# A change to a kernel

A Trainium2 kernel in raw Bass. Each change is traced through the code before it is run; then its result is given, and at the end why.

## The inputs

From the reference program:

~~~python
kernel_name = 'mk_lm_tower_d1_tok_ids256_r4_9adb26'
~~~

The reference program's inputs, by name, type and shape:

~~~text
x: int32 [32, 256]
L0_tok_a_n: float32 [50257, 64]
L0_tok_b_n: float32 [50257, 64]
L0_tok_rule_transform: float32 [100, 64, 64]
L0_tok_token_rules: int32 [50257]
L0_tok_proj_w: float32 [64, 64]
L0_tok_proj_b: float32 [64]
L0_attn_w_qkv: float32 [1536, 64]
L0_attn_w_out: float32 [64, 512]
L0_attn_b_out: float32 [64]
L0_ffn_Wg: float32 [64, 8]
L0_ffn_bg: float32 [8]
L0_ffn_W1: float32 [8, 64, 128]
L0_ffn_b1: float32 [8, 128]
L0_ffn_W2: float32 [8, 128, 64]
L0_ffn_b2: float32 [8, 64]
~~~

## The kernel

This version passes the check below. Parts that the changes do not touch are left out, as marked.

~~~python
from contextlib import ExitStack
import concourse.bass as bass
from concourse import mybir
from concourse.alu_op_type import AluOpType as ALU
F32, F16, BF16 = mybir.dt.float32, mybir.dt.float16, mybir.dt.bfloat16
I32, U32 = mybir.dt.int32, mybir.dt.uint32
ACT = mybir.ActivationFunctionType
AX = mybir.AxisListType
P = 128
EPS = 1e-5
PI = 3.141592653589793
ROUND = 12582912.0
RSQRT_SEED = 1597463007.0
NEWTON = 3
FAR = -1e30
class Steps:
    def __init__(self, eng, sem, base=0):
        self.eng, self.sem, self.base, self.n = eng, sem, base, 0
    def go(self, ins):
        ins.then_inc(self.sem, 1)
        self.n += 1
    def sync(self, alone=None):
        self.eng.wait_ge(self.sem, self.base + self.n)
        if alone is not None:
            self.eng.sem_inc(alone, 1)
    def then(self, ins, alone=None):
        self.go(ins)
        self.sync(alone)
def wait_past(eng, sem, value):
    if not isinstance(value, int) or value > 0:
        eng.wait_ge(sem, value)
def program(nc, x, tables, rule_transform, token_rules, proj_w, proj_b, w_qkv, w_out, b_out,
            wg, bg, w1, b1, w2, b2, out):
    B, S = x.shape
    V, NR = token_rules.shape[0], rule_transform.shape[0]
    D = proj_w.shape[0]
    H = w_qkv.shape[0] // (3 * D)
    E, _, HID = w1.shape
    T = B * S
    TPS = S // P
    NC = T // P
    W = 32
    SLOTS = T // W + NR
    SPT = P // W
    NG = SLOTS // SPT
    assert SLOTS % SPT == 0
    NPOS = SLOTS * W
    GB = 8
    NB_FULL, NB_REST = NG // GB, NG % GB
    NBATCH = NB_FULL + (NB_REST > 0)
    QB = GB * SPT
    SPG = 2
    TG = SPG * TPS
    NGRP = B // SPG
    GT = TG * P
    RB = 8
    CPB = 5
    with ExitStack() as ctx:
        def sb(name, shape, dt):
            return ctx.enter_context(nc.sbuf_tensor(name, shape, dt))
        def sem(name):
            return ctx.enter_context(nc.semaphore(name))
        bank = [ctx.enter_context(nc.psum_tensor(f"bank{i}", [P, 512], F32)) for i in range(8)]
        by_position = nc.dram_tensor("by_position", (NPOS, D), F32).ap()
# ... lines 65 to 70 left out
        before = sb("before", [P, P], BF16)
# ... lines 72 to 84 left out
        fold = sb("fold", [P, NR * D], F32)
# ... lines 86 to 98 left out
        start_a = sb("start_a", [P, NR], BF16)
        start_b = sb("start_b", [P, NR], BF16)
        ranked = sb("ranked", [P, CPB * NR], F32)
        pos_f = sb("pos_f", [P, NC], F32)
        pos_i = sb("pos_i", [P, NC], I32)
        pos_t = sb("pos_t", [P, NC], I32)
        pos_p = sb("pos_p", [P, NC], F32)
        pos_g = sb("pos_g", [P, NC], F32)
        id_f = sb("id_f", [P, NC], F32)
        NH = 4
        is_part = sb("is_part", [P, NH, P], F32)
        is_tile = sb("is_tile", [P, NH, NG], F32)
        spos_f = sb("spos_f", [P, NG], F32)
        spos_i = sb("spos_i", [P, NG], I32)
        col_i = sb("col_i", [P, 1], I32)
        col_j = sb("col_j", [P, 1], I32)
        col_n = sb("col_n", [P, 1], BF16)
        col_end = sb("col_end", [P, 1], F32)
        past = sb("past", [P, SLOTS], BF16)
        slot_f = sb("slot_f", [1, NBATCH * QB], F32)
        slot_at = sb("slot_at", [1, NBATCH * QB], I32)
        feats = sb("feats", [P, GB, D + 1], F32)
        feats_t = sb("feats_t", [P, GB * P], F32)
        mapped = sb("mapped", [W, QB * D], F32)
        h_all = sb("h_all", [P, NC, D], F32)
        wn = sb("wn", [D, 3 * H, D], F32)
        wc = sb("wc", [D, 2 * H, D], F32)
        wo = sb("wo", [D, H * D], F32)
        wo_t = sb("wo_t", [D, H, D], F32)
        wtmp = sb("wtmp", [P, 2 * H * D], F32)
        wkv_h = sb("wkv_h", [P, 2 * H * D], F16)
        wkv_l = sb("wkv_l", [P, 2 * H * D], F16)
        p_t = sb("p_t", [P, H // 2, P], F32)
        q_w = sb("q_w", [D, H, D], F32)
        fro = sb("fro", [D, 2 * H + E], F32)
        fro_all = sb("fro_all", [P, 2 * H + E], F32)
        fro_root = sb("fro_root", [P, 2 * H + E], F32)
        scale_up = sb("scale_up", [P, 2 * H + E], F32)
        scale_dn = sb("scale_dn", [P, 2 * H + E], F32)
        inv_c2 = sb("inv_c2", [P, 2 * H], F32)
# ... lines 139 to 170 left out
        NT = TG * (2 * H + 2)
# ... lines 172 to 212 left out
        cleared = sem("cleared")
# ... lines 214 to 226 left out
        nslots_ready, ends_done, past_ready, slots_done, slots_ready = (
            sem(n) for n in ("nslots_ready", "ends_done", "past_ready", "slots_done", "slots_ready"))
        sorted_ready, pos_ready = sem("sorted_ready"), sem("pos_ready")
        angle_steps, angles_ready, trig_ready = sem("angle_steps"), sem("angles_ready"), sem("trig_ready")
        rows_in = [sem(f"rows_in{i}") for i in range(NBATCH)]
        rows_arrived = sem("rows_arrived")
        feats_steps, feats_ready, feats_turned, feats_t_ready = (
            sem(n) for n in ("feats_steps", "feats_ready", "feats_turned", "feats_t_ready"))
        slots_mapped, mapped_ready, mapped_out = (
            sem(n) for n in ("slots_mapped", "mapped_ready", "mapped_out"))
        h_in = [sem(f"h_in{i}") for i in range(NGRP)]
        h_arrived = sem("h_arrived")
        ln1_steps, kvn_steps, ln2_steps, mask_steps, m_steps, h2_steps = (
            sem(n) for n in ("ln1_steps", "kvn_steps", "ln2_steps", "mask_steps", "m_steps", "h2_steps"))
        x1_turned, x1_t_ready, rs_steps = sem("x1_turned"), sem("x1_t_ready"), sem("rs_steps")
        kv_done, sq_ready, sums_ready = sem("kv_done"), sem("sq_ready"), sem("sums_ready")
        xs_ready, g_done, g_ready = sem("xs_ready"), sem("g_done"), sem("g_ready")
        t_done, t_ready, m_done, attn_done = sem("t_done"), sem("t_ready"), sem("m_done"), sem("attn_done")
        x2_turned, x2_t_ready = sem("x2_turned"), sem("x2_t_ready")
# ... lines 246 to 249 left out
        pe_waited, dve_waited, act_waited = sem("pe_waited"), sem("dve_waited"), sem("act_waited")
        LN_STEPS = 5 + 3
        KVN_STEPS = 2 + 1
        ANGLE_STEPS = 3
        RS_STEPS = 2 + 3 * NEWTON
        MASK_STEPS = 3 + 2 * TG + 3
        M_STEPS = 5
        H2_STEPS = 2
        halves = 2 * TG
        def cols_by(c):
            return c + 1 + c // 2 + 1
        def at_work(i):
            return tuple(0 <= g < NGRP for g in (i, i - 1, i - 2, i - 3, i + 1, i + 2))
        block = ctx.enter_context(nc.Block())
        @block.sync
        def _(sp):
            sp.dma_start(ids[:, :].rearrange("p (b s) -> p b s", s=TPS),
                         x.rearrange("b (p s) -> p b s", s=TPS)).then_inc(ids_in, 16)
            sp.dma_start(fold[0:D, :].rearrange("d (r e) -> d r e", e=D),
                         rule_transform.rearrange("r d e -> d r e")).then_inc(fold_in, 16)
            sp.dma_start(pwb[:, 0:D], proj_w).then_inc(fold_in, 16)
            sp.dma_start(pwb[:, D:D + 1], proj_b.rearrange("(d o) -> d o", o=1)).then_inc(fold_in, 16)
            sp.dma_start(wn[:, :, :], w_qkv.rearrange("(g e) d -> e g d", e=D)).then_inc(qkv_in, 16)
            sp.dma_start(wo[:, :], w_out).then_inc(wo_in, 16)
            for half in range(2):
                sp.dma_start(w1f[half * D:(half + 1) * D, :, :],
                             w1.rearrange("e d h -> d e h")).then_inc(w1_in, 16)
            sp.dma_start(w2f[:, :, :], w2.rearrange("e h d -> h e d")).then_inc(w2_in, 16)
            for half in range(2):
                sp.dma_start(wgf[half * D:(half + 1) * D, :], wg).then_inc(small_in, 16)
            sp.wait_ge(cleared, 3)
            sp.dma_start(b2f[E:2 * E, :], b2).then_inc(small_in, 16)
            sp.dma_start(b1t[:, :], b1).then_inc(small_in, 16)
            sp.dma_start(bg_all[:, :], bg.partition_broadcast(P)).then_inc(small_in, 16)
            sp.dma_start(bo_all[:, :], b_out.partition_broadcast(P)).then_inc(small_in, 16)
            posv = by_position[0:NB_FULL * QB * W, :].rearrange("(k q p) d -> k p q d", p=W, q=QB)
            with sp.Fori(0, NB_FULL) as k:
                sp.wait_ge(mapped_ready, k + 1)
                sp.dma_start(posv[k], mapped[:, :].rearrange("p (q d) -> p q d", d=D)).then_inc(mapped_out, 16)
            if NB_REST:
                sp.wait_ge(mapped_ready, NBATCH)
                sp.dma_start(by_position[NB_FULL * QB * W:NPOS, :].rearrange("(q p) d -> p q d", p=W),
                             mapped[:, 0:NB_REST * SPT * D].rearrange("p (q d) -> p q d", d=D)
                             ).then_inc(mapped_out, 16)
            outv = out.rearrange("(g q) (p s) d -> g p q (s d)", q=SPG, s=TPS)
            with sp.Fori(0, NGRP) as g:
                sp.wait_ge(out_ready, g + 1)
                sp.dma_start(outv[g], outb[:, :, :].rearrange("p (q s) d -> p q (s d)", s=TPS)
                             ).then_inc(out_sent, 16)
            sp.wait_ge(out_sent, 16 * NGRP)
        @block.gpsimd
        def _(pool):
            def triangle(c, t, base):
                c.then(pool.memset(t[:, :], 0.0))
                c.then(pool.affine_select(t[:, :], t[:, :], pattern=[[-1, P]], compare_op=ALU.is_ge,
                                          fill=1.0, base=base, channel_multiplier=1))
            def identity(c, t, off, diagonal):
                n = t.shape[1]
                c.then(pool.memset(t[:, :], off))
                c.then(pool.affine_select(t[:, :], t[:, :], pattern=[[-1, n]], compare_op=ALU.not_equal,
                                          fill=diagonal, base=0, channel_multiplier=1))
            def count(c, t, first=0):
                c.then(pool.iota(t[:, :], pattern=[[1, t.shape[1]]], base=first, channel_multiplier=0,
                                 allow_small_or_imprecise_dtypes=True))
# ... lines 314 to 317 left out
            assert c.n == CONST_FIRST
            pool.wait_ge(ids_in, 16)
            for t in range(NC):
                pool.indirect_dma_start(rules_i[:, t:t + 1], None, token_rules.rearrange("(v o) -> v o", o=1),
# ... lines 322 to 338 left out
            assert c.n == CONSTS
            pool.wait_ge(pos_p_ready, 1)
            for c in range(1, NC, 2):
                if c >= NH:
                    pool.wait_ge(cols_used, c - NH + 1)
                pool.tensor_scalar(is_part[:, c % NH, :], part_iota[:, :], pos_p[:, c:c + 1], None,
                                   ALU.is_equal).then_inc(parts_ready, 1)
            pool.wait_ge(sorted_ready, 1)
            pool.wait_ge(ranks_used, RANK_BANKS)
            for k in range(NBATCH):
                for t in range(k * GB, min(k * GB + GB, NG)):
                    pool.indirect_dma_start(rows[:, t * 2 * D:(t + 1) * 2 * D], None, tables,
                                            bass.IndirectOffsetOnAxis(ap=spos_i[:, t:t + 1], axis=0)
                                            ).then_inc(rows_in[k], 16)
                if k:
                    pool.wait_ge(rows_in[k - 1], 16 * GB)
                    pool.sem_inc(rows_arrived, 1)
            pool.wait_ge(rows_in[NBATCH - 1], 16 * (NG - (NBATCH - 1) * GB))
            pool.sem_inc(rows_arrived, 1)
            pool.wait_ge(mapped_out, 16 * NBATCH)
            pool.wait_ge(pos_ready, 1)
            for g in range(NGRP):
                for t in range(g * TG, (g + 1) * TG):
                    pool.indirect_dma_start(h_all[:, t, :], None, by_position,
                                            bass.IndirectOffsetOnAxis(ap=pos_i[:, t:t + 1], axis=0)
                                            ).then_inc(h_in[g], 16)
                if g:
                    pool.wait_ge(h_in[g - 1], 16 * TG)
                    pool.sem_inc(h_arrived, 1)
            pool.wait_ge(h_in[NGRP - 1], 16 * TG)
            pool.sem_inc(h_arrived, 1)
        @block.scalar
        def _(act):
            act.wait_ge(wc_done, 1)
            act.activation(wc[:, 0:H, :], bank[4][0:D, :].rearrange("p (h d) -> p h d", d=D), ACT.Copy).then_inc(wc_ready, 1)
            act.activation(wc[:, H:2 * H, :], bank[5][0:D, :].rearrange("p (h d) -> p h d", d=D), ACT.Copy).then_inc(wc_ready, 1)
            act.wait_ge(wot_done, 1)
            act.activation(wo_t[:, :, :], bank[7][0:D, :].rearrange("p (h d) -> p h d", d=D), ACT.Copy).then_inc(wot_ready, 1)
            act.wait_ge(fro_copied, 1)
            act.activation(fro_root[:, :], fro_all[:, :], ACT.Sqrt).then_inc(root_ready, 1)
            act.wait_ge(pq_done, 1)
            for i in range(2):
                act.activation(p_t[:, :, i * D:(i + 1) * D],
                               bank[2][:, 0:H // 2 * D].rearrange("p (h d) -> p h d", d=D), ACT.Copy).then_inc(pq_ready, 1)
            act.activation(q_w[:, :, :], bank[3][0:D, :].rearrange("p (h d) -> p h d", d=D), ACT.Copy,
                           scale=1.0 / S).then_inc(pq_ready, 1)
            with act.Fori(0, FOLD_LOOPS) as k:
                for j in range(4):
                    act.wait_ge(folded_done, 4 * k + j + 1)
                    act.activation(fold[0:D + 1, bass.ds(FOLD * (4 * k + j), FOLD)], bank[j][0:D + 1, 0:FOLD],
                                   ACT.Copy).then_inc(folded, 1)
            def trigs(k, tiles):
                lo, hi = trig[:, bass.ds(k * GB, tiles), 0, :], trig[:, bass.ds(k * GB, tiles), 1, :]
                act.wait_ge(angles_ready, k + 1)
                act.sem_inc(act_waited, 1)
                act.activation(lo, hi, ACT.Abs).then_inc(trig_ready, 1)
                act.wait_ge(trig_ready, 3 * k + 1)
                act.sem_inc(act_waited, 1)
                act.activation(hi, hi, ACT.Sin, scale=2 * PI / V).then_inc(trig_ready, 1)
                act.activation(lo, lo, ACT.Sin, scale=-2 * PI / V, bias=half_pi[:, 0:1]).then_inc(trig_ready, 1)
            def batch_evac(k, tiles):
                wait_past(act, slots_mapped, 4 * k)
                for j in range(2):
                    n = min(max(tiles - 4 * j, 0), 4)
                    if n:
                        act.wait_ge(feats_turned, 2 * k + j + 1)
                        act.activation(feats_t[0:D + 1, 4 * j * P:(4 * j + n) * P], bank[4 + j][0:D + 1, 0:n * P],
                                       ACT.Copy).then_inc(feats_t_ready, 1)
                wait_past(act, mapped_out, 16 * k)
                for j in range(4):
                    n = min(max(tiles * SPT - 8 * j, 0), 8)
                    if n:
                        act.wait_ge(slots_mapped, 4 * k + j + 1)
                        ins = act.activation(mapped[:, 8 * j * D:(8 * j + n) * D], bank[j][0:W, 0:n * D], ACT.Copy)
                ins.then_inc(mapped_ready, 1)
            trigs(0, GB)
            trigs(1, GB)
            batch_evac(0, GB)
            with act.Fori(1, NB_FULL - 1) as k:
                trigs(k + 1, GB)
                batch_evac(k, GB)
            if NB_REST:
                trigs(NB_FULL, NB_REST)
            batch_evac(NB_FULL - 1, GB)
            if NB_REST:
                batch_evac(NB_FULL, NB_REST)
            def x1_evac(g, par):
                act.wait_ge(x1_turned, g + 1)
                wait_past(act, attn_done, g - 1)
                act.activation(x1_t[par][:, :], bank[1][:, :].bitcast(F16)[:, 0:GT], ACT.Copy).then_inc(x1_t_ready, 1)
            def square(g, j):
                act.wait_ge(kv_done, halves * g + j + 1)
                wait_past(act, sums_ready, halves * g + j - 3)
                act.activation(sq[:, j % 4, :], bank[j % 2][:, :], ACT.Square).then_inc(sq_ready, 1)
            def g_evac(g):
                for s in range(SPG):
                    act.wait_ge(g_done, SPG * g + s + 1)
                    act.activation(g_sb[:, s, :], bank[2 + s][0:D, :], ACT.Copy).then_inc(g_ready, 1)
            def t_evac(g, s):
                wait_past(act, m_done, g)
                act.wait_ge(t_done, SPG * g + s + 1)
                act.activation(t_sb[:, :, s, :], bank[2 + s][:, 0:H // 2 * D].rearrange("p (h d) -> p h d", d=D),
                               ACT.Copy).then_inc(t_ready, 1)
            def x2_evac(g, par):
                act.wait_ge(x2_turned, g + 1)
                wait_past(act, w1_done, E * (g - 1))
                act.activation(x2_t[par][:, :], bank[7][:, :].bitcast(F16)[:, 0:GT], ACT.Copy).then_inc(x2_t_ready, 1)
            def mask_evac(g, par):
                act.wait_ge(mask_turned, g + 1)
                wait_past(act, back_done, g - 1)
                act.activation(mask_t[par][:, :], bank[7][0:2 * E, :].bitcast(BF16)[:, 0:GT], ACT.Copy
                               ).then_inc(mask_t_ready, 1)
            def gelu(g, e):
                act.wait_ge(w1_done, E * g + e + 1)
                wait_past(act, w2_done, E * g + e - 1)
                act.activation(hid[:, e % 2, :], bank[4 + e % 2][:, :], ACT.Gelu, bias=b1t[:, e:e + 1],
                               scale=scale_dn[:, 2 * H + e:2 * H + e + 1]).then_inc(gelu_ready, 1)
            def y_evac(g):
                act.wait_ge(w2_done, E * g + E)
                wait_past(act, back_done, g)
                act.activation(y_t[:, :], bank[6][0:D, :], ACT.Copy).then_inc(y_t_ready, 1)
            def step(i, par, att, mid, ffn, end, more, _):
                def squares(*js):
                    if att:
                        for j in js:
                            square(i, j)
                def gelus(*es):
                    if ffn:
                        for e in es:
                            gelu(i - 2, e)
                squares(0, 1)
                if ffn:
                    mask_evac(i - 2, par)
                if end:
                    gelu(i - 3, 7)
                squares(2, 3)
                if mid:
                    t_evac(i - 1, 0)
                if end:
                    y_evac(i - 3)
                squares(4)
                if mid:
                    t_evac(i - 1, 1)
                squares(5, 6, 7)
                gelus(0, 1, 2, 3, 4)
                if att:
                    g_evac(i)
                if mid:
                    x2_evac(i - 1, 1 - par)
                gelus(5)
                if more:
                    x1_evac(i + 1, 1 - par)
                gelus(6)
# ... lines 492 to 500 left out
        def _(pe):
            pe.wait_ge(const_first, CONST_FIRST)
            pe.wait_ge(cleared, 4)
            pe.wait_ge(qkv_in, 16)
            for i in range(2):
# ... lines 506 to 517 left out
            pe.wait_ge(fro_ready, 1)
            pe.matmul(bank[6][:, 0:2 * H + E], ones_f[0:D, :], fro[:, :], start=True, stop=True).then_inc(fro_done, 1)
            pe.wait_ge(wc_ready, 2)
            pe.wait_ge(wot_ready, 1)
# ... lines 522 to 531 left out
            for j in range(4):
                pe.matmul(bank[j][0:D + 1, 0:FOLD], pwb[:, :], fold[0:D, FOLD * j:FOLD * (j + 1)],
                          start=True, stop=True).then_inc(folded_done, 1)
            with pe.Fori(1, FOLD_LOOPS) as k:
                for j in range(4):
                    pe.wait_ge(folded, 4 * k + j - 3)
                    pe.matmul(bank[j][0:D + 1, 0:FOLD], pwb[:, :], fold[0:D, bass.ds(FOLD * (4 * k + j), FOLD)],
                              start=True, stop=True).then_inc(folded_done, 1)
            pe.wait_ge(counts_ready, 1)
            pe.wait_ge(folded, 4 * FOLD_LOOPS)
            pe.matmul(bank[0][:, 0:NR], ones_bf[:, :], run3[:, NC, :], start=True, stop=True)
            pe.matmul(bank[1][0:NR, 0:1], run3[:, NC, :], ones_bf[:, 0:1], start=True, stop=True).then_inc(totals_done, 1)
            pe.wait_ge(const_sort, CONST_SORT)
            pe.wait_ge(nslots_ready, 1)
            pe.matmul(bank[1][0:NR, 4:5], upto[0:NR, 0:NR], col_n[0:NR, :], start=True, stop=True).then_inc(ends_done, 1)
            pe.wait_ge(past_ready, 1)
            pe.matmul(bank[1][0:1, 0:SLOTS], ones_bf[0:NR, 0:1], past[0:NR, :], start=True, stop=True).then_inc(slots_done, 1)
            pe.wait_ge(starts_ready, 1)
            for k in range(RANK_BANKS):
                if k >= 4:
                    pe.wait_ge(ranks_used, k - 3)
                for c in range(k * CPB, min(k * CPB + CPB, NC)):
                    o = bank[2 + k % 4][:, (c % CPB) * NR:(c % CPB + 1) * NR]
                    pe.matmul(o, before[:, :], has3[:, c, :], start=True, stop=False)
                    pe.matmul(o, ones_bf[:, :], run3[:, c, :], start=False, stop=False)
                    pe.matmul(o, ones_bf[:, :], start_a[:, :], start=False, stop=False)
                    ins = pe.matmul(o, ones_bf[:, :], start_b[:, :], start=False, stop=True)
                ins.then_inc(ranks_done, 1)
            for c in range(NC):
                pe.wait_ge(cols_ready, cols_by(c))
                if c % 2:
                    pe.wait_ge(parts_ready, c // 2 + 1)
                pe.matmul(bank[6][:, 0:NG], is_part[:, c % NH, :], is_tile[:, c % NH, :],
                          start=(c == 0), stop=(c == NC - 1)).then_inc(cols_used, 1)
            def batch(k, tiles):
                pe.wait_ge(feats_ready, k + 1)
                for j in range(2):
                    for t in range(4 * j, min(4 * j + 4, tiles)):
                        ins = pe.transpose(bank[4 + j][0:D + 1, (t - 4 * j) * P:(t - 4 * j + 1) * P], feats[:, t, :],
                                           eye_f[:, :])
                    if 4 * j < tiles:
                        ins.then_inc(feats_turned, 1)
                for j in range(4):
                    n = min(max(tiles * SPT - 8 * j, 0), 8)
                    if j in (0, 2) and 2 * j < tiles:
                        pe.wait_ge(feats_t_ready, 2 * k + j // 2 + 1)
                    if n:
                        _, at = nc.values_load_multi_w_load_instructions(
                            slot_at[0:1, bass.ds(QB * k + 8 * j, 8)], engines=[mybir.EngineType.PE],
                            min_val=0, max_val=(NR - 1) * D,
                            skip_runtime_bounds_check_because="the least of it and the last rule's is stored")
                    for q in range(n):
                        s = 8 * j + q
                        ins = pe.matmul(bank[j][0:W, q * D:(q + 1) * D], feats_t[:, s * W:(s + 1) * W],
                                        fold[:, bass.ds(at[q], D)], start=True, stop=True)
                    if n:
                        ins.then_inc(slots_mapped, 1)
            pe.wait_ge(slots_ready, 1)
            pe.wait_ge(sorted_ready, 1)
            pe.wait_ge(ranks_used, RANK_BANKS)
            pe.wait_ge(cleared, 8)
            batch(0, GB)
            with pe.Fori(1, NB_FULL) as k:
                pe.wait_ge(mapped_ready, k)
                batch(k, GB)
            if NB_REST:
                pe.wait_ge(mapped_ready, NB_FULL)
                batch(NB_FULL, NB_REST)
            def x1_turn(g):
                pe.wait_ge(ln1_steps, LN_STEPS * (g + 1))
                wait_past(pe, sq_ready, halves * g)
                for t in range(TG):
                    ins = pe.transpose(bank[1][:, :].bitcast(F16)[:, t * P:(t + 1) * P],
                                       x1_16[:, t, :, :].rearrange("p a d -> p (a d)"), eye_16[:, :])
                ins.then_inc(x1_turned, 1)
            def kv(g, par, j):
                if j == 0:
                    pe.wait_ge(x1_t_ready, g + 1)
                wait_past(pe, sq_ready, halves * g + j - 1)
                cols = slice(j % 2 * H * D, (j % 2 + 1) * H * D)
                lhs = x1_t[par][:, j // 2 * P:(j // 2 + 1) * P]
                pe.matmul(bank[j % 2][:, :], lhs, wkv_h[:, cols], start=True, stop=False)
                pe.matmul(bank[j % 2][:, :], lhs, wkv_l[:, cols], start=False, stop=True).then_inc(kv_done, 1)
            def gram(g, par):
                wait_past(pe, m_steps, M_STEPS * g)
# ... lines 617 to 631 left out
            def p_times(g):
                pe.wait_ge(t_ready, SPG * (g + 1))
                for h in range(H // 2):
                    ins = pe.matmul(bank[2][:, 0:SPG * D], p_t[:, h, :], t_sb[:, h, :, :].rearrange("p s d -> p (s d)"),
                                    start=(h == 0), stop=(h == H // 2 - 1))
                ins.then_inc(m_done, 1)
# ... lines 638 to 658 left out
            def mask_turn(g):
                pe.wait_ge(mask_steps, MASK_STEPS * (g + 1))
                for t in range(TG):
                    ins = pe.transpose(bank[7][0:2 * E, :].bitcast(BF16)[:, t * P:(t + 1) * P],
                                       mask[:, t, :, :].rearrange("p a e -> p (a e)"), eye_bf[:, :])
                ins.then_inc(mask_turned, 1)
            def up(g, par, e):
# ... lines 666 to 670 left out
                pe.matmul(o, w1_l[:, e, :], x2_t[par][:, :], start=False, stop=False)
                pe.matmul(o, far[:, e, :], mask_t[par][:, :], start=False, stop=True).then_inc(w1_done, 1)
            def down(g, e):
                pe.wait_ge(gelu_ready, E * g + e + 1)
                if e == 0:
                    wait_past(pe, y_t_ready, g)
                pe.matmul(bank[6][0:D, :], w2f[:, e, :], hid[:, e % 2, :], start=(e == 0), stop=(e == E - 1)
                          ).then_inc(w2_done, 1)
# ... lines 679 to 689 left out
            def step(i, par, att, mid, ffn, end, more, _):
                def kvs(*js):
                    if att:
                        for j in js:
                            kv(i, par, j)
                def expert(e):
                    if ffn:
                        up(i - 2, par, e)
                        if e:
                            down(i - 2, e - 1)
                kvs(0, 1)
                if ffn:
                    mask_turn(i - 2)
                if end:
                    up(i - 3, 1 - par, 7)
                    down(i - 3, 6)
                kvs(2, 3)
                if mid:
                    times_q(i - 1, 0)
                if end:
                    down(i - 3, 7)
                kvs(4)
                if mid:
                    times_q(i - 1, 1)
                kvs(5)
                if end:
                    back(i - 3, 1 - par, i - 1 if mid or ffn else NGRP)
                kvs(6, 7)
                if mid:
                    p_times(i - 1)
                expert(0)
                expert(1)
                if mid:
                    attend(i - 1, 1 - par)
                expert(2)
                expert(3)
                expert(4)
                if att:
                    gram(i, par)
                if mid:
                    x2_turn(i - 1)
                expert(5)
                if more:
                    x1_turn(i + 1)
                if mid:
                    gate(i - 1, 1 - par)
                expert(6)
            pe.wait_ge(const_made, CONSTS)
            pe.wait_ge(weights_ready, 1)
            pe.wait_ge(mapped_ready, NBATCH)
            x1_turn(0)
            for i in range(4):
                step(i, i % 2, *at_work(i))
            with pe.Fori(2, NGRP // 2 - 1) as k:
                step(2 * k, 0, *at_work(4))
                step(2 * k + 1, 1, *at_work(4))
            for i in range(NGRP - 2, NGRP + 3):
                step(i, i % 2, *at_work(i))
        @block.vector
        def _(dve):
            dve.memset(ones_bf[:, :], 1.0).then_inc(cleared, 1)
            dve.memset(ones_f[:, :], 1.0).then_inc(cleared, 1)
            dve.memset(b2f[:, :], 0.0).then_inc(cleared, 1)
            dve.memset(run3[:, 0, :], 0.0).then_inc(cleared, 1)
            dve.memset(zeros[:, :], 0.0).then_inc(cleared, 1)
            dve.memset(half_pi[:, :], PI / 2).then_inc(cleared, 1)
            dve.memset(feats[:, :, D:D + 1], 1.0).then_inc(cleared, 1)
            dve.memset(feats_t[D:P, :], 0.0).then_inc(cleared, 1)
            dve.memset(fold[D:P, :], 0.0).then_inc(cleared, 1)
            dve.memset(slot_at[:, :], 0).then_inc(cleared, 1)
            dve.wait_ge(cleared, 10)
            s = Steps(dve, prep_steps)
            dve.wait_ge(wc_ready, 2)
            t3 = wtmp[0:D, :].rearrange("p (g d) -> p g d", d=D)
            s.then(dve.tensor_tensor(t3, wc[:, :, :], wc[:, :, :], ALU.mult))
            s.then(dve.tensor_reduce(fro[:, 0:2 * H], t3, AX.X, ALU.add))
            dve.wait_ge(w1_in, 32)
            t3 = wtmp[0:D, :].rearrange("p (e h) -> p e h", h=HID)
            s.then(dve.tensor_tensor(t3, w1f[0:D, :, :], w1f[0:D, :, :], ALU.mult))
            dve.tensor_reduce(fro[:, 2 * H:2 * H + E], t3, AX.X, ALU.add).then_inc(fro_ready, 1)
# ... lines 770 to 778 left out
            for i in range(2):
                ins = dve.tensor_tensor(wtmp[:, i * H * D:(i + 1) * H * D].rearrange("p (h d) -> p h d", d=D),
                                        bank[i][:, :].rearrange("p (h d) -> p h d", d=D),
                                        scale_up[:, i * H:(i + 1) * H].unsqueeze(2).broadcast_to([P, H, D]), ALU.mult)
                ins.then_inc(wt_used, 1) if i else s.then(ins)
            dve.wait_ge(wt_used, 1)
            s.then(dve.tensor_copy(wkv_h[:, :], wtmp[:, :]))
# ... lines 786 to 803 left out
            for b in range(RB):
# ... lines 805 to 809 left out
                for c in range(b * n, (b + 1) * n):
                    ins = dve.tensor_tensor(run3[:, c + 1, :], run3[:, c, :], has3[:, c, :], ALU.add)
                    ins.then_inc(counts_ready, 1) if c == NC - 1 else s.then(ins)
            dve.wait_ge(totals_done, 1)
            s.then(dve.tensor_copy(tot_i[:, :], bank[0][:, 0:NR]))
# ... lines 815 to 833 left out
            s.then(dve.tensor_scalar(slot_f[:, 0:SLOTS], bank[1][0:1, 0:SLOTS], float(NR - 1), float(D),
                                     ALU.min, ALU.mult))
            dve.tensor_copy(slot_at[:, 0:SLOTS], slot_f[:, 0:SLOTS]).then_inc(slots_ready, 1)
            for k in range(RANK_BANKS):
                c0, c1 = k * CPB, min(k * CPB + CPB, NC)
# ... lines 839 to 851 left out
            for c in range(NC):
                if c >= NH:
                    dve.wait_ge(cols_used, c - NH + 1)
                if c % 2 == 0:
                    dve.tensor_scalar(is_part[:, c % NH, :], part_iota[:, :], pos_p[:, c:c + 1], None,
# ... lines 857 to 861 left out
            dve.tensor_copy(spos_i[:, :], spos_f[:, :]).then_inc(sorted_ready, 1)
            def angles(k, tiles):
                s = Steps(dve, angle_steps, ANGLE_STEPS * k)
                lo, hi = trig[:, bass.ds(k * GB, tiles), 0, :], trig[:, bass.ds(k * GB, tiles), 1, :]
                s.then(dve.tensor_tensor(lo, spos_f[:, bass.ds(k * GB, tiles)].unsqueeze(2).broadcast_to([P, tiles, D]),
                                         freq[:, :].unsqueeze(1).broadcast_to([P, tiles, D]), ALU.mult))
                s.then(dve.tensor_scalar(hi, lo, 1.0 / V, ROUND, ALU.mult, ALU.add))
                s.then(dve.tensor_scalar(hi, hi, ROUND, float(V), ALU.subtract, ALU.mult))
                assert s.n == ANGLE_STEPS
                dve.tensor_tensor(hi, lo, hi, ALU.subtract).then_inc(angles_ready, 1)
            def features(k, tiles):
                dve.wait_ge(rows_arrived, k + 1)
                dve.wait_ge(trig_ready, 3 * (k + 1))
                wait_past(dve, feats_turned, 2 * k)
                r = rows[:, bass.ds(k * GB * 2 * D, tiles * 2 * D)]
                dve.tensor_tensor(r, r, trig[:, bass.ds(k * GB, tiles), :, :].rearrange("p t a d -> p (t a d)"), ALU.mult
                                  ).then_inc(feats_steps, 1)
                dve.wait_ge(feats_steps, k + 1)
                r4 = r.rearrange("p (t a d) -> p t a d", a=2, d=D)
                dve.tensor_tensor(feats[:, 0:tiles, 0:D], r4[:, :, 0, :], r4[:, :, 1, :], ALU.add
                                  ).then_inc(feats_ready, 1)
            angles(0, GB)
            angles(1, GB)
            features(0, GB)
            with dve.Fori(1, NB_FULL - 1) as k:
                angles(k + 1, GB)
                features(k, GB)
            if NB_REST:
                angles(NB_FULL, NB_REST)
            features(NB_FULL - 1, GB)
            if NB_REST:
                features(NB_FULL, NB_REST)
            def rsqrt(i):
                s = Steps(dve, rs_steps, RS_STEPS * i)
                u, n, y, t = nt_u[:, :], nt_i[:, :], nt_y[:, :], nt_t[:, :]
                s.then(dve.tensor_scalar(n, u.bitcast(I32), 1, None, ALU.logical_shift_right))
                s.then(dve.tensor_scalar(y.bitcast(I32), n, -1.0, RSQRT_SEED, ALU.mult, ALU.add))
                for _ in range(NEWTON):
                    s.then(dve.tensor_tensor(t, y, y, ALU.mult))
                    s.then(dve.scalar_tensor_tensor(t, t, -0.5, u, ALU.mult, ALU.mult))
                    s.then(dve.scalar_tensor_tensor(y, t, 1.5, y, ALU.add, ALU.mult))
                assert s.n == RS_STEPS
# ... lines 904 to 918 left out
            def h_of(g):
                return h_all[:, bass.ds(TG * g, TG), :]
            def ln1_center(g, par):
                dve.wait_ge(h_arrived, g + 1)
                wait_past(dve, g_done, SPG * (g - 1))
                center_ops(Steps(dve, ln1_steps, LN_STEPS * g), h_of(g), 0, x1[par], NT1)
            def ln1_normal(g, par):
                wait_past(dve, x1_turned, g)
                normal_ops(Steps(dve, ln1_steps, LN_STEPS * g), x1[par], x1_16, NT1)
            def sums(g, j):
                dve.wait_ge(sq_ready, halves * g + j + 1)
                dve.tensor_reduce(ssq[:, j // 2, j % 2 * H:(j % 2 + 1) * H],
                                  sq[:, j % 4, :].rearrange("p (h d) -> p h d", d=D), AX.X, ALU.add
                                  ).then_inc(sums_ready, 1)
            def kv_norms(g):
                s = Steps(dve, kvn_steps, KVN_STEPS * g)
                dve.wait_ge(sums_ready, halves * (g + 1))
                u = nt_u[:, 0:NT1].rearrange("p (t k) -> p t k", k=2 * H)
                s.then(dve.tensor_tensor(u, ssq[:, :, :], inv_c2[:, :].unsqueeze(1).broadcast_to([P, TG, 2 * H]), ALU.mult))
                s.then(dve.tensor_scalar(nt_u[:, 0:NT1], nt_u[:, 0:NT1], EPS, None, ALU.add))
# ... lines 939 to 967 left out
            def ln2_center(g, par):
                center_ops(Steps(dve, ln2_steps, LN_STEPS * g), h2[par], 1, x2[:, :, :], NT2)
            def ln2_normal(g):
                wait_past(dve, x2_turned, g)
                normal_ops(Steps(dve, ln2_steps, LN_STEPS * g), x2[:, :, :], x2_16, NT2)
            def choose(g):
                s = Steps(dve, mask_steps, MASK_STEPS * g)
                dve.wait_ge(gate_done, g + 1)
                wait_past(dve, mask_turned, g)
                s.then(dve.tensor_tensor(score[:, :, :], bank[7][:, 0:TG * E].rearrange("p (t e) -> p t e", e=E),
                                         bg_all[:, :].unsqueeze(1).broadcast_to([P, TG, E]), ALU.add), alone=dve_waited)
                for t in range(TG):
                    s.go(dve.max(top[:, t, :], score[:, t, :]))
                s.sync(alone=dve_waited)
                for t in range(TG):
                    s.go(dve.max_index(top_at[:, t, :], top[:, t, :], score[:, t, :]))
                s.sync()
                s.then(dve.tensor_copy(top_f[:, :, :], top_at[:, :, 0:2]))
                for n, one in enumerate((is0, is1)):
                    s.go(dve.tensor_tensor(one[:, :, :], expert_iota[:, :].unsqueeze(1).broadcast_to([P, TG, E]),
                                             top_f[:, :, n:n + 1].broadcast_to([P, TG, E]), ALU.is_equal))
                s.sync()
                s.then(dve.tensor_tensor(mask[:, :, 1, :], is0[:, :, :], is1[:, :, :], ALU.add))
                s.then(dve.tensor_scalar(mask[:, :, 0, :], mask[:, :, 1, :], -1.0, 1.0, ALU.mult, ALU.add))
                assert s.n == MASK_STEPS
            def finish(g, par):
                dve.wait_ge(back_done, g + 1)
                wait_past(dve, out_sent, 16 * g)
                dve.tensor_tensor(outb[:, :, :], bank[7][:, 0:TG * D].rearrange("p (t d) -> p t d", d=D), h2[par],
                                  ALU.add).then_inc(out_ready, 1)
            def step(i, par, att, mid, ffn, end, more, more2):
                if att:
                    for j in range(5):
                        sums(i, j)
                if end:
                    finish(i - 3, 1 - par)
                if att:
                    for j in range(5, halves):
                        sums(i, j)
                    kv_norms(i)
                if mid:
                    split_m(i - 1)
                    add_attention(i - 1, 1 - par)
                    ln2_center(i - 1, 1 - par)
                if att or mid:
                    rsqrt(i + 1)
                if att:
                    scale_x(i, par)
                if mid:
                    ln2_normal(i - 1)
                if more:
                    ln1_normal(i + 1, 1 - par)
                if more2:
                    ln1_center(i + 2, par)
                if mid:
                    choose(i - 1)
            dve.memset(nt_u[:, :], 1.0).then_inc(cleared, 1)
            dve.wait_ge(cleared, 11)
            ln1_center(0, 0)
            rsqrt(0)
            ln1_normal(0, 0)
            ln1_center(1, 1)
            for i in range(4):
                step(i, i % 2, *at_work(i))
            with dve.Fori(2, NGRP // 2 - 1) as k:
                step(2 * k, 0, *at_work(4))
                step(2 * k + 1, 1, *at_work(4))
            for i in range(NGRP - 2, NGRP + 3):
                step(i, i % 2, *at_work(i))
CONST_FIRST = 2 + 2 + 1
CONST_SORT = 4 + 4
CONSTS = 2 + 2 + 1 + 2
FOLD = 400
FOLD_LOOPS = 4
RANK_BANKS = 13
def kernel(**inputs):
# ... lines 1044 to 1054 left out
    for name, a in laid.items():
        a = np.ascontiguousarray(a)
        arrays[f"in_{name}"] = a
        args.append(nc.dram_tensor(f"in_{name}", a.shape, mybir.dt.from_np(a.dtype), kind="ExternalInput").ap())
    shape = (*laid["x"].shape, laid["L0_tok_proj_w"].shape[0])
    out = nc.dram_tensor("out_0", shape, F32, kind="ExternalOutput").ap()
# ... lines 1061 to 1064 left out
~~~

## The check

Each version is built for the chip and then run in the instruction-level simulator with its race detector on. The run must end, and the outputs must be finite and agree with the reference within bounds. A version can fail by a data race, a semaphore race, a deadlock, NaN or inf, wrong values, a read of memory that it has not written, or a refusal by the build. The simulator fills memory that was never written with NaN and refuses most reads of bytes that still belong to an earlier tile.

## Change 1, to the kernel above

~~~diff
--- before.py
+++ after.py
@@ -105,8 +105,7 @@
         pos_p = sb("pos_p", [P, NC], F32)
         pos_g = sb("pos_g", [P, NC], F32)
         id_f = sb("id_f", [P, NC], F32)
-        NH = 4
-        is_part = sb("is_part", [P, NH, P], F32)
+        NH = 8
         is_tile = sb("is_tile", [P, NH, NG], F32)
         spos_f = sb("spos_f", [P, NG], F32)
         spos_i = sb("spos_i", [P, NG], I32)
@@ -118,14 +117,17 @@
         slot_f = sb("slot_f", [1, NBATCH * QB], F32)
         slot_at = sb("slot_at", [1, NBATCH * QB], I32)
         feats = sb("feats", [P, GB, D + 1], F32)
-        feats_t = sb("feats_t", [P, GB * P], F32)
-        mapped = sb("mapped", [W, QB * D], F32)
+        feats_t0 = sb("feats_t0", [P, GB * P], F32)
+        mapped_all = sb("mapped_all", [2 * W, QB * D], F32)
+        mapped = [mapped_all[p * W:(p + 1) * W, :] for p in range(2)]
         h_all = sb("h_all", [P, NC, D], F32)
         wn = sb("wn", [D, 3 * H, D], F32)
         wc = sb("wc", [D, 2 * H, D], F32)
         wo = sb("wo", [D, H * D], F32)
         wo_t = sb("wo_t", [D, H, D], F32)
         wtmp = sb("wtmp", [P, 2 * H * D], F32)
+        is_part = wtmp[:, 0:NH * P].rearrange("p (c q) -> p c q", q=P)
+        feats_t = [feats_t0, wtmp]
         wkv_h = sb("wkv_h", [P, 2 * H * D], F16)
         wkv_l = sb("wkv_l", [P, 2 * H * D], F16)
         p_t = sb("p_t", [P, H // 2, P], F32)
@@ -256,6 +258,10 @@
         M_STEPS = 5
         H2_STEPS = 2
         halves = 2 * TG
+        def tiles_of(k):
+            return GB if k < NB_FULL else NB_REST
+        MAPPED = sum(-(-tiles_of(k) * SPT // 8) for k in range(NBATCH))
+        FIRST_REST = 2 * (NB_FULL // 2 - 1)
         def cols_by(c):
             return c + 1 + c // 2 + 1
         def at_work(i):
@@ -283,13 +289,18 @@
             sp.dma_start(bg_all[:, :], bg.partition_broadcast(P)).then_inc(small_in, 16)
             sp.dma_start(bo_all[:, :], b_out.partition_broadcast(P)).then_inc(small_in, 16)
             posv = by_position[0:NB_FULL * QB * W, :].rearrange("(k q p) d -> k p q d", p=W, q=QB)
-            with sp.Fori(0, NB_FULL) as k:
-                sp.wait_ge(mapped_ready, k + 1)
-                sp.dma_start(posv[k], mapped[:, :].rearrange("p (q d) -> p q d", d=D)).then_inc(mapped_out, 16)
+            def store(k, par):
+                sp.wait_ge(mapped_ready, 4 * (k + 1))
+                sp.dma_start(posv[k], mapped[par].rearrange("p (q d) -> p q d", d=D)).then_inc(mapped_out, 16)
+            with sp.Fori(0, NB_FULL // 2) as k:
+                store(2 * k, 0)
+                store(2 * k + 1, 1)
+            if NB_FULL % 2:
+                store(NB_FULL - 1, 0)
             if NB_REST:
-                sp.wait_ge(mapped_ready, NBATCH)
+                sp.wait_ge(mapped_ready, MAPPED)
                 sp.dma_start(by_position[NB_FULL * QB * W:NPOS, :].rearrange("(q p) d -> p q d", p=W),
-                             mapped[:, 0:NB_REST * SPT * D].rearrange("p (q d) -> p q d", d=D)
+                             mapped[NB_FULL % 2][:, 0:NB_REST * SPT * D].rearrange("p (q d) -> p q d", d=D)
                              ).then_inc(mapped_out, 16)
             outv = out.rearrange("(g q) (p s) d -> g p q (s d)", q=SPG, s=TPS)
             with sp.Fori(0, NGRP) as g:
@@ -396,32 +407,41 @@
                 act.sem_inc(act_waited, 1)
                 act.activation(hi, hi, ACT.Sin, scale=2 * PI / V).then_inc(trig_ready, 1)
                 act.activation(lo, lo, ACT.Sin, scale=-2 * PI / V, bias=half_pi[:, 0:1]).then_inc(trig_ready, 1)
-            def batch_evac(k, tiles):
-                wait_past(act, slots_mapped, 4 * k)
+            def turned_evac(k, par, tiles):
+                wait_past(act, slots_mapped, 4 * (k - 1))
                 for j in range(2):
                     n = min(max(tiles - 4 * j, 0), 4)
                     if n:
                         act.wait_ge(feats_turned, 2 * k + j + 1)
-                        act.activation(feats_t[0:D + 1, 4 * j * P:(4 * j + n) * P], bank[4 + j][0:D + 1, 0:n * P],
+                        act.activation(feats_t[par][0:D + 1, 4 * j * P:(4 * j + n) * P], bank[4 + j][0:D + 1, 0:n * P],
                                        ACT.Copy).then_inc(feats_t_ready, 1)
-                wait_past(act, mapped_out, 16 * k)
-                for j in range(4):
+            def mapped_evac(k, par, tiles, js):
+                if 0 in js:
+                    wait_past(act, mapped_out, 16 * (k - 1))
+                for j in js:
                     n = min(max(tiles * SPT - 8 * j, 0), 8)
                     if n:
                         act.wait_ge(slots_mapped, 4 * k + j + 1)
-                        ins = act.activation(mapped[:, 8 * j * D:(8 * j + n) * D], bank[j][0:W, 0:n * D], ACT.Copy)
-                ins.then_inc(mapped_ready, 1)
+                        act.activation(mapped[par][:, 8 * j * D:(8 * j + n) * D],
+                                       bank[j][par * W:(par + 1) * W, 0:n * D], ACT.Copy).then_inc(mapped_ready, 1)
+            def batch(k, par, tiles, tiles1, tiles2):
+                if tiles2:
+                    trigs(k + 2, tiles2)
+                mapped_evac(k, par, tiles, (0, 1))
+                if tiles1:
+                    turned_evac(k + 1, 1 - par, tiles1)
+                mapped_evac(k, par, tiles, (2, 3))
             trigs(0, GB)
             trigs(1, GB)
-            batch_evac(0, GB)
-            with act.Fori(1, NB_FULL - 1) as k:
-                trigs(k + 1, GB)
-                batch_evac(k, GB)
-            if NB_REST:
-                trigs(NB_FULL, NB_REST)
-            batch_evac(NB_FULL - 1, GB)
-            if NB_REST:
-                batch_evac(NB_FULL, NB_REST)
+            turned_evac(0, 0, GB)
+            for k in range(2):
+                batch(k, k, GB, GB, GB)
+            with act.Fori(1, FIRST_REST // 2) as k:
+                batch(2 * k, 0, GB, GB, GB)
+                batch(2 * k + 1, 1, GB, GB, GB)
+            for k in range(FIRST_REST, NBATCH):
+                batch(k, k % 2, tiles_of(k), tiles_of(k + 1) if k + 1 < NBATCH else 0,
+                      tiles_of(k + 2) if k + 2 < NBATCH else 0)
             def x1_evac(g, par):
                 act.wait_ge(x1_turned, g + 1)
                 wait_past(act, attn_done, g - 1)
@@ -563,40 +583,50 @@
                     pe.wait_ge(parts_ready, c // 2 + 1)
                 pe.matmul(bank[6][:, 0:NG], is_part[:, c % NH, :], is_tile[:, c % NH, :],
                           start=(c == 0), stop=(c == NC - 1)).then_inc(cols_used, 1)
-            def batch(k, tiles):
+            def turn(k, tiles):
                 pe.wait_ge(feats_ready, k + 1)
+                wait_past(pe, feats_t_ready, 2 * k)
                 for j in range(2):
                     for t in range(4 * j, min(4 * j + 4, tiles)):
                         ins = pe.transpose(bank[4 + j][0:D + 1, (t - 4 * j) * P:(t - 4 * j + 1) * P], feats[:, t, :],
                                            eye_f[:, :])
                     if 4 * j < tiles:
                         ins.then_inc(feats_turned, 1)
-                for j in range(4):
+            def map_slots(k, par, tiles, js):
+                for j in js:
                     n = min(max(tiles * SPT - 8 * j, 0), 8)
-                    if j in (0, 2) and 2 * j < tiles:
+                    if n == 0:
+                        continue
+                    if j in (0, 2):
                         pe.wait_ge(feats_t_ready, 2 * k + j // 2 + 1)
-                    if n:
-                        _, at = nc.values_load_multi_w_load_instructions(
-                            slot_at[0:1, bass.ds(QB * k + 8 * j, 8)], engines=[mybir.EngineType.PE],
-                            min_val=0, max_val=(NR - 1) * D,
-                            skip_runtime_bounds_check_because="the least of it and the last rule's is stored")
+                    wait_past(pe, mapped_ready, 4 * k + j - 3)
+                    _, at = nc.values_load_multi_w_load_instructions(
+                        slot_at[0:1, bass.ds(QB * k + 8 * j, 8)], engines=[mybir.EngineType.PE],
+                        min_val=0, max_val=(NR - 1) * D,
+                        skip_runtime_bounds_check_because="the least of it and the last rule's is stored")
                     for q in range(n):
                         s = 8 * j + q
-                        ins = pe.matmul(bank[j][0:W, q * D:(q + 1) * D], feats_t[:, s * W:(s + 1) * W],
-                                        fold[:, bass.ds(at[q], D)], start=True, stop=True)
-                    if n:
-                        ins.then_inc(slots_mapped, 1)
+                        ins = pe.matmul(bank[j][par * W:(par + 1) * W, q * D:(q + 1) * D],
+                                        feats_t[par][:, s * W:(s + 1) * W], fold[:, bass.ds(at[q], D)],
+                                        start=True, stop=True)
+                    ins.then_inc(slots_mapped, 1)
+            def batch(k, par, tiles, tiles1):
+                map_slots(k, par, tiles, (0, 1))
+                if tiles1:
+                    turn(k + 1, tiles1)
+                map_slots(k, par, tiles, (2, 3))
             pe.wait_ge(slots_ready, 1)
             pe.wait_ge(sorted_ready, 1)
             pe.wait_ge(ranks_used, RANK_BANKS)
-            pe.wait_ge(cleared, 8)
-            batch(0, GB)
-            with pe.Fori(1, NB_FULL) as k:
-                pe.wait_ge(mapped_ready, k)
-                batch(k, GB)
-            if NB_REST:
-                pe.wait_ge(mapped_ready, NB_FULL)
-                batch(NB_FULL, NB_REST)
+            pe.wait_ge(cleared, 11)
+            turn(0, GB)
+            for k in range(2):
+                batch(k, k, GB, GB)
+            with pe.Fori(1, FIRST_REST // 2) as k:
+                batch(2 * k, 0, GB, GB)
+                batch(2 * k + 1, 1, GB, GB)
+            for k in range(FIRST_REST, NBATCH):
+                batch(k, k % 2, tiles_of(k), tiles_of(k + 1) if k + 1 < NBATCH else 0)
             def x1_turn(g):
                 pe.wait_ge(ln1_steps, LN_STEPS * (g + 1))
                 wait_past(pe, sq_ready, halves * g)
@@ -736,7 +766,7 @@
                 expert(6)
             pe.wait_ge(const_made, CONSTS)
             pe.wait_ge(weights_ready, 1)
-            pe.wait_ge(mapped_ready, NBATCH)
+            pe.wait_ge(mapped_ready, MAPPED)
             x1_turn(0)
             for i in range(4):
                 step(i, i % 2, *at_work(i))
@@ -754,7 +784,7 @@
             dve.memset(zeros[:, :], 0.0).then_inc(cleared, 1)
             dve.memset(half_pi[:, :], PI / 2).then_inc(cleared, 1)
             dve.memset(feats[:, :, D:D + 1], 1.0).then_inc(cleared, 1)
-            dve.memset(feats_t[D:P, :], 0.0).then_inc(cleared, 1)
+            dve.memset(feats_t0[D:P, :], 0.0).then_inc(cleared, 1)
             dve.memset(fold[D:P, :], 0.0).then_inc(cleared, 1)
             dve.memset(slot_at[:, :], 0).then_inc(cleared, 1)
             dve.wait_ge(cleared, 10)
@@ -880,17 +910,18 @@
                 r4 = r.rearrange("p (t a d) -> p t a d", a=2, d=D)
                 dve.tensor_tensor(feats[:, 0:tiles, 0:D], r4[:, :, 0, :], r4[:, :, 1, :], ALU.add
                                   ).then_inc(feats_ready, 1)
+            dve.memset(feats_t[1][D:P, :], 0.0).then_inc(cleared, 1)
             angles(0, GB)
             angles(1, GB)
+            angles(2, GB)
             features(0, GB)
-            with dve.Fori(1, NB_FULL - 1) as k:
-                angles(k + 1, GB)
+            with dve.Fori(1, NB_FULL - 2) as k:
+                angles(k + 2, GB)
                 features(k, GB)
-            if NB_REST:
-                angles(NB_FULL, NB_REST)
-            features(NB_FULL - 1, GB)
-            if NB_REST:
-                features(NB_FULL, NB_REST)
+            for k in range(NB_FULL - 2, NBATCH):
+                if k + 2 < NBATCH:
+                    angles(k + 2, tiles_of(k + 2))
+                features(k, tiles_of(k))
             def rsqrt(i):
                 s = Steps(dve, rs_steps, RS_STEPS * i)
                 u, n, y, t = nt_u[:, :], nt_i[:, :], nt_y[:, :], nt_t[:, :]
@@ -1022,7 +1053,7 @@
                 if mid:
                     choose(i - 1)
             dve.memset(nt_u[:, :], 1.0).then_inc(cleared, 1)
-            dve.wait_ge(cleared, 11)
+            dve.wait_ge(cleared, 12)
             ln1_center(0, 0)
             rsqrt(0)
             ln1_normal(0, 0)
~~~

### Trace

1. Hunks in order.
- NH goes 4 to 8; `is_tile` grows; `is_part` is no longer its own buffer.
- `feats_t0` is new, `mapped_all` is [2*W, QB*D], `mapped` becomes two 32-partition halves, `is_part` becomes a view of `wtmp`, and `feats_t = [feats_t0, wtmp]`.
- `tiles_of`, `MAPPED` and `FIRST_REST` are added.
- SP: `store(k, par)` waits on `mapped_ready` in fours and increments `mapped_out`.
- ACT: `batch_evac` is split into `turned_evac` and `mapped_evac`; trigs run two ahead.
- PE: `turn` and `map_slots`; outputs at partitions par*W of banks 0-3; per-bank waits on `mapped_ready`; `cleared` 11.
- PE main wait becomes MAPPED. DVE: memsets of feats_t0 and feats_t[1], angles two ahead, final `cleared` wait 12.

2. Sizes. `bank[j % 2][:, :]` takes H*D columns, so H*D = 512; `x1_16` flattened "(a d)" is 128 wide, so D = 64 and H = 8. FOLD*4*FOLD_LOOPS = 6400 = NR*D gives NR = 100. Thirteen rank banks of 5, and GT = 512, fit NC = 64, TG = 4. SLOTS = 356, SPT = 4, NG = 89, NB_FULL = 11, NB_REST = 1, NBATCH = 12, QB = 32. `wtmp` has 1024 fp32 columns; NH*P = 1024 and GB*P = 1024 both fit. Space per partition: is_part -2048 B, is_tile +4*89*4 = +1424 B, mapped unchanged per partition. It shrinks.

3. Ring of 8 in `is_part`/`is_tile`. At c = 8 DVE, which writes both there, waits `cols_used` 1, the matmul of c = 0, which read slot 0. At c = 63 both writers, Pool and DVE, wait 56, the matmul of c = 55, also slot 7. `cols_by(c)` counts c+1 tile increments plus c//2+1 even part increments, independent of NH. Sound.

4. Does `is_part` overwrite live `wtmp`? The visible prep reads, such as `s.then(dve.tensor_copy(wkv_h[:, :], wtmp[:, :]))`, precede the sort on DVE, and Pool's odd columns wait `pos_p_ready`. Lines 786 to 803 are left out, so the last prep reader is unseen and nothing is claimed about it.

5. `feats_t[1]`: rows D:P are zeroed by a DVE memset after the spos copy. That copy depends on bank 6; its wait is among lines 857-861, left out. The memset is `cleared` number 11 (ten earlier, with `dve.wait_ge(cleared, 10)`). PE waits 11 before turn(0). Could the nt_u memset supply the eleventh? It is twelfth and comes after features, which wait on `feats_turned` from a PE already past 11. ACT's first write of feats_t[1] waits `feats_turned` 3, which PE gives after that. Row D, zeroed by the memset, is then overwritten by `[0:D + 1]`. Order holds.

6. PE output at partitions 32:64 for par 1, M = 32. The Trainium skill's TensorE page takes the column tile from the output's start partition, at 0/32/64/96, so 32 is legal. ACT reads `bank[j][32:64]` and writes mapped[1] at 32:64, lanes aligned.

7. Banks 0-3. Batch k, bank j waits `mapped_ready` 4k+j-3. For k = 1, j = 0 that is 1: evac (0,0). For k = 5, j = 2: 19 = evac (4,2). For k = 11, j = 0: 41 = evac (10,0). One ACT increment per bank in order; MAPPED = 44+1 = 45. No PE write meets an ACT read in a bank, even across quadrants.

8. Banks 4-5 and feats_t. turn(k) waits `feats_t_ready` 2k, both evacuations of k-1. turned_evac(k) waits `slots_mapped` 4(k-1), all maps through k-2, the last reader of that half. At k = 11 one transpose group: `feats_turned` 23, awaited as 2*11+0+1 = 23. DVE features(k) still waits `feats_turned` 2k before overwriting feats.

9. Loop coverage. ACT and PE: 0,1; Fori(1,4) gives 2..7; then 8..11. trigs: 0,1, then 2..9, 10, and 11 with one tile. DVE: angles 0,1,2, Fori(1,9) angles 3..10 with features 1..8, then angles 11, features 9, 10, 11. SP: 0..9, 10 in half 0, 11 in half 1. Consistent.

10. Cycle? ACT trigs(k+2) needs angles(k+2), issued before features(k) on DVE. PE turn(k+1) needs features(k+1), which needs turn(k), the gathered rows and trigs(k+1), earlier on ACT. ACT turned_evac(k+1) needs maps of k-1, and PE bank 2 of k needs evac (k-1,2), earlier on ACT. No cycle.

11. `mapped_out`. Earlier, `wait_past(act, mapped_out, 16 * k)` preceded the evacuation that raised `mapped_ready`, so store k could only be issued after stores 0..k-1 had fully landed: one in flight. Now the wait is `16 * (k - 1)`, in `mapped_evac`, when 0 is in js. What holds back store 1? Only `sp.wait_ge(mapped_ready, 4 * (k + 1))` = 8. ACT raises it to 8 by evacuating batch 1 into half 1; k = 0 and k = 1 skip the mapped_out wait (-16 and 0). So stores 0 and 1 can both be in flight on `mapped_out`.

12. Follow k = 2. ACT waits `mapped_out` 16 and then writes mapped[0], which store 0 reads. The 16 is meant to be store 0's. The skill's DMA page says a DMA's increments come separately from its engines, and that with two DMAs in flight on one semaphore a wait can pass on the later one's early completions; HWDGE completion is not FIFO per issuer. Store 1 can give some of the 16 while an engine of store 0 still reads mapped[0].

13. Does anything else order store 0 before store 1 or before evac (2,0)? SP has no other wait between them, PE does not wait `mapped_out`, and Pool waits `mapped_out` 192 only after everything. Nothing closes it. The same recurs at k = 3..11: wait 16(k-1) with store k-1 possibly outstanding beside store k-2. By contrast the code gives `rows_in` and `h_in` one semaphore per batch where several are outstanding.

14. Weighing. Indices, shapes, bank ordering, aliasing and progress hold on the printed lines. The standing fault is the `mapped_out` wait, which increments of two unordered DMAs can meet; it first arises at batch 2. It also leaves a possible data race on mapped[0], but the ambiguous wait is the primary item and would be met first. Values in a typical timing would still be right, so only the detector would see it. The forecast is a semaphore race; the doubt is whether the detector treats same-queue DMAs as ordered.

Verdict before the run: it fails with a semaphore race (chance of passing: 17 in 100).

### Result

The version was refused by the build.

~~~text
AssertionError: matmul with a register-addressed operand needs every operand at partition 0; out starts at partition 32
  line 520, in program: @block.tensor
  line 624, in _: batch(k, k, GB, GB)
  line 614, in batch: map_slots(k, par, tiles, (0, 1))
  line 609, in map_slots: ins = pe.matmul(bank[j][par * W:(par + 1) * W, q * D:(q + 1) * D],
~~~

## Trying a fix

The build refuses a register-addressed matmul whose output starts at partition 32. In `map_slots`, `fold[:, bass.ds(at[q], D)]` takes its address from a register, and the change put the output at `bank[j][par * W:(par + 1) * W, ...]`. With W = 32, `batch(k, k, GB, GB)` builds k = 0 at partition 0 and k = 1 at 32. The output has to start at 0 for both parities, and the evacuation has to read it there. The wait for `mapped_ready` 4k+j-3 already frees each bank, so only `mapped` needs two halves. Steps 11 to 13 also hold: stores k-2 and k-1 share `mapped_out`, and nothing orders their increments, so a wait can mix them. One semaphore per half, waited at 8(k-par), cures that hidden fault.

~~~diff
--- before.py
+++ after.py
@@ -235,6 +235,6 @@
         feats_steps, feats_ready, feats_turned, feats_t_ready = (
             sem(n) for n in ("feats_steps", "feats_ready", "feats_turned", "feats_t_ready"))
-        slots_mapped, mapped_ready, mapped_out = (
-            sem(n) for n in ("slots_mapped", "mapped_ready", "mapped_out"))
+        slots_mapped, mapped_ready = sem("slots_mapped"), sem("mapped_ready")
+        mapped_out = [sem(f"mapped_out{i}") for i in range(2)]
         h_in = [sem(f"h_in{i}") for i in range(NGRP)]
         h_arrived = sem("h_arrived")
@@ -292,5 +292,5 @@
             def store(k, par):
                 sp.wait_ge(mapped_ready, 4 * (k + 1))
-                sp.dma_start(posv[k], mapped[par].rearrange("p (q d) -> p q d", d=D)).then_inc(mapped_out, 16)
+                sp.dma_start(posv[k], mapped[par].rearrange("p (q d) -> p q d", d=D)).then_inc(mapped_out[par], 16)
             with sp.Fori(0, NB_FULL // 2) as k:
                 store(2 * k, 0)
@@ -302,5 +302,5 @@
                 sp.dma_start(by_position[NB_FULL * QB * W:NPOS, :].rearrange("(q p) d -> p q d", p=W),
                              mapped[NB_FULL % 2][:, 0:NB_REST * SPT * D].rearrange("p (q d) -> p q d", d=D)
-                             ).then_inc(mapped_out, 16)
+                             ).then_inc(mapped_out[NB_FULL % 2], 16)
             outv = out.rearrange("(g q) (p s) d -> g p q (s d)", q=SPG, s=TPS)
             with sp.Fori(0, NGRP) as g:
@@ -367,5 +367,6 @@
             pool.wait_ge(rows_in[NBATCH - 1], 16 * (NG - (NBATCH - 1) * GB))
             pool.sem_inc(rows_arrived, 1)
-            pool.wait_ge(mapped_out, 16 * NBATCH)
+            for par in range(2):
+                pool.wait_ge(mapped_out[par], 16 * ((NBATCH + 1 - par) // 2))
             pool.wait_ge(pos_ready, 1)
             for g in range(NGRP):
@@ -418,5 +419,5 @@
             def mapped_evac(k, par, tiles, js):
                 if 0 in js:
-                    wait_past(act, mapped_out, 16 * (k - 1))
+                    wait_past(act, mapped_out[par], 8 * (k - par))
                 for j in js:
                     n = min(max(tiles * SPT - 8 * j, 0), 8)
@@ -424,5 +425,5 @@
                         act.wait_ge(slots_mapped, 4 * k + j + 1)
                         act.activation(mapped[par][:, 8 * j * D:(8 * j + n) * D],
-                                       bank[j][par * W:(par + 1) * W, 0:n * D], ACT.Copy).then_inc(mapped_ready, 1)
+                                       bank[j][0:W, 0:n * D], ACT.Copy).then_inc(mapped_ready, 1)
             def batch(k, par, tiles, tiles1, tiles2):
                 if tiles2:
@@ -607,5 +608,5 @@
                     for q in range(n):
                         s = 8 * j + q
-                        ins = pe.matmul(bank[j][par * W:(par + 1) * W, q * D:(q + 1) * D],
+                        ins = pe.matmul(bank[j][0:W, q * D:(q + 1) * D],
                                         feats_t[par][:, s * W:(s + 1) * W], fold[:, bass.ds(at[q], D)],
                                         start=True, stop=True)
~~~

All three matmul operands now start at partition 0, and each bank is still evacuated before its reuse. Batches 2 and 3 both wait for 16 on their own half's semaphore, and Pool waits for 96 on each, six stores apiece. SBUF use is unchanged; one semaphore is added. The new risk is the ScalarE copy from partitions 0:32 to 32:64. The `wtmp` alias also rests on left-out lines, so a pass is likely but not sure. Chance of passing: 71 in 100.

The patched version passed the check.

The run confirms that the build accepts the output at partition 0 and that the check passes; the patched version was not run on a chip. The patch cures the fault and keeps the batch pipelining, giving up the 32:64 output rows. "only `mapped` needs two halves" is too narrow: `feats_t` keeps two buffers as well. The `mapped_out` split was not tested alone, so no run shows that the single semaphore fails the check.

## Why change 1 failed

The rule that decides is the builder's: a register address for one operand binds the start partition of all of them. The register here is loaded from `slot_at`. Before the change the same `fold` operand was register-addressed too, and what protected the matmul was its output, always `bank[j][0:W, ...]`.

On a chip. The build refuses this version, so no program exists and nothing reaches a chip.

The trace in hindsight. Step 6 went wrong. It took "M = 32" at partition 32 as legal because an output may start at 0/32/64/96, the Trainium skill's rule for tile positions. It judged the output alone and did not pair it with `fold[:, bass.ds(at[q], D)]` in the same instruction. The printed diff shows both operands side by side, and the old code kept such matmuls at `[0:W]`. The builder's rule is narrower than the skill's and does not contradict it.

Step 14 repeats the error: it counts the shapes as holding and so forecasts a run-time fault, though the build check precedes any run.

The race of steps 11 to 13 was never reached, because the build stopped first. The reasoning holds: store 1's increments are ordered neither after the wait for 16 nor after store 0's increments. In the patched version ACT waits `mapped_out[par]` for `8 * (k - par)`, so each semaphore has at most one store outstanding.

To carry over. When a change moves a matmul's output or input to another start partition, check every operand of that instruction together, and see whether any is addressed by a register: this builder then wants all of them at partition 0, even where 32 is a legal tile position.
